# A change to a kernel

A Trainium2 kernel in raw Bass. Each change is traced through the code before it is run; then its result is given, and at the end why.

## The inputs

The reference program's inputs, by name, type and shape:

~~~text
x: float32 [32, 64, 256]
ctx_512: float32 [32, 1601, 128]
L0_xattn_Wq: float32 [256, 256]
L0_xattn_bq: float32 [256]
L0_xattn_Wk: float32 [128, 256]
L0_xattn_bk: float32 [256]
L0_xattn_Wv: float32 [128, 256]
L0_xattn_bv: float32 [256]
L0_xattn_Wo: float32 [256, 256]
L0_xattn_bo: float32 [256]
L0_attn_w_qkv: float32 [256, 768]
L0_ffn_gate_w: float32 [8, 256]
L0_ffn_rms_w: float32 [256]
L0_ffn_W1: float32 [8, 704, 256]
L0_ffn_W2: float32 [8, 704, 256]
L0_ffn_W3: float32 [8, 256, 704]
L1_xattn_Wq: float32 [256, 256]
L1_xattn_Wkv: float32 [512, 128]
L1_xattn_Wo: float32 [256, 256]
L1_attn_W_in: float32 [1024, 256]
L1_attn_W_out: float32 [256, 512]
L1_attn_conv_w_fwd: float32 [512, 4]
L1_attn_conv_b_fwd: float32 [512]
L1_attn_Wx_fwd: float32 [96, 512]
L1_attn_Wdt_fwd: float32 [512, 64]
L1_attn_bdt_fwd: float32 [512]
L1_attn_A_log_fwd: float32 [512, 16]
L1_attn_D_fwd: float32 [512]
L1_attn_conv_w_rev: float32 [512, 4]
L1_attn_conv_b_rev: float32 [512]
L1_attn_Wx_rev: float32 [96, 512]
L1_attn_Wdt_rev: float32 [512, 64]
L1_attn_bdt_rev: float32 [512]
L1_attn_A_log_rev: float32 [512, 16]
L1_attn_D_rev: float32 [512]
L1_ffn_wi_w: float32 [1024, 256]
L1_ffn_wo_w: float32 [256, 1024]
L1_ffn_lora_As: float32 [8, 16, 256]
L1_ffn_lora_Bs: float32 [8, 1024, 16]
L1_ffn_top_k_indices: int32 [2]
L1_ffn_top_k_values: float32 [2]
~~~

## The kernel

This version passes the check below. Parts that the changes do not touch are left out, as marked.

~~~python
import concourse.bass as bass
from concourse import mybir
from concourse.alu_op_type import AluOpType as ALU
from contextlib import ExitStack
F32 = mybir.dt.float32
F32R = mybir.dt.float32r
U32 = mybir.dt.uint32
I32 = mybir.dt.int32
ACT = mybir.ActivationFunctionType
AX = mybir.AxisListType
ds = bass.ds
P = 128
B, LQ, D = 32, 64, 256
LKV, DC = 1601, 128
H, DH = 16, 16
TOK = B * LQ
NT = TOK // P
KD = D // P
NB = 512
NBLK = TOK // NB
TPB = NB // P
LN_EPS, RMS_EPS = 1e-5, 1e-6
KT = -(-LKV // P)
KLAST = LKV - (KT - 1) * P
PAIRS = H // 2
# ... lines 26 to 36 left out
FF, RANK = 1024, 16
CF = FF // P
def alloc(nc, ctx):
    def sb(name, shape, dt=F32):
        return ctx.enter_context(nc.sbuf_tensor(name, shape, dt))
    def ps(name, shape, dt=F32):
        return ctx.enter_context(nc.psum_tensor(name, shape, dt))
    def sem(name):
        s = ctx.enter_context(nc.semaphore(name))
        sem.taken.append(s)
        return s
    sem.taken = []
# ... lines 49 to 54 left out
                def _(sp):
                    for s in sem.taken:
                        sp.sem_clear(s)
    ctx.push(clear)
    return ctx.enter_context(nc.Block())
def normed(nc, ctx, tag):
    return ctx.enter_context(nc.sbuf_tensor(f"{tag}_xnT", [P, KD, TOK + P], F32))
def layer_norm(nc, tag, x_sb, xnT, ident, rms=None, rows=None, loads=None):
    UT = 4
    with ExitStack() as ctx:
        sb, ps, sem = alloc(nc, ctx)
        stats = sb(f"{tag}_stats", [P, NT, 6])
        moments = sb(f"{tag}_moments", [P, NT, 2])
        std = sb(f"{tag}_std", [P, NT])
        rstd = sb(f"{tag}_rstd", [P, NT])
        eps = sb(f"{tag}_eps", [P, 2])
        xn = sb(f"{tag}_xn", [P, UT, D])
# ... lines 72 to 78 left out
        stats_done = sem(f"{tag}_stats_done")
        moments_done = sem(f"{tag}_moments_done")
        std_done = sem(f"{tag}_std_done")
        chain = sem(f"{tag}_chain")
        eps_done = sem(f"{tag}_eps_done")
        xn_done = sem(f"{tag}_xn_done")
        transposed = sem(f"{tag}_transposed")
        copied = sem(f"{tag}_copied")
        block = open_block(nc, ctx, sem)
# ... lines 88 to 93 left out
        def _(sp):
            if loads is not None:
                loads(sp)
# ... lines 97 to 166 left out
        def _(pe):
            pe.sem_inc(transposed, UT)
            pe.sem_inc(copied, UT)
            with pe.Fori(0, NT // UT) as turn:
                for j in range(UT):
                    t = turn * UT + j
                    pe.wait_ge(xn_done, t + 1)
                    pe.wait_ge(copied, t + 1)
                    for c in range(KD):
                        ins = nc.tensor.transpose(xT[:, j, c * P:(c + 1) * P], xn[:, j, c * P:(c + 1) * P], ident[:, :])
                    ins.then_inc(transposed, 1)
def cross_attention(nc, tag, x_sb, ident, x_sel, pair_mask, ctxT, wq, wk, wv, wo, bq, bv, bo, source=None):
# ... lines 179 to 184 left out
    UT = 4
    TURNS = NT // UT
    PAIRS = NT // 2
    QUERIES = [(c, blk) for blk in range(NBLK) for c in range(KD)]
    WARM = 24
# ... lines 190 to 228 left out
    ORDER = PROLOGUE + [op for s in range(STEPS) for op in step_ops(s)] + [("P", STEPS - 1), ("S", B - 1), ("W", B // 2 - 1)]
# ... lines 230 to 236 left out
    with ExitStack() as ctx:
        sb, ps, sem = alloc(nc, ctx)
# ... lines 239 to 249 left out
        wk_hi = sb(f"{tag}_wk_hi", [P, D], F32R)
        wk_lo = sb(f"{tag}_wk_lo", [P, D], F32R)
# ... lines 252 to 256 left out
        xnT = sb(f"{tag}_xnT", [P, KD, TOK])
        xn = sb(f"{tag}_xn", [P, UT, D])
        stats = sb(f"{tag}_stats", [P, NT, 6])
        moments = sb(f"{tag}_moments", [P, NT, 2])
        std = sb(f"{tag}_std", [P, NT])
        rstd = sb(f"{tag}_rstd", [P, NT])
        offset = sb(f"{tag}_offset", [P, NT])
        eps = sb(f"{tag}_eps", [P, 1])
        warm = sb(f"{tag}_warm", [P, 1])
# ... lines 266 to 270 left out
        w_in = sem(f"{tag}_w_in")
        eps_done = sem(f"{tag}_eps_done")
        stats_done = sem(f"{tag}_stats_done")
        moments_done = sem(f"{tag}_moments_done")
        std_done = sem(f"{tag}_std_done")
        rstd_done = sem(f"{tag}_rstd_done")
        offset_done = sem(f"{tag}_offset_done")
        xn_done = sem(f"{tag}_xn_done")
# ... lines 279 to 292 left out
        def loads(sp):
            if source is not None:
                sp.dma_start(ident[:, :], source[1]).then_inc(ident_in, 16)
            load_x(sp, 0)
            sp.dma_start(wk_sb[:, :], wk).then_inc(k_in, 16)
            sp.dma_start(raw[:, 0, :], ctxT[0, :, :]).then_inc(ctx_in[0], 16)
            sp.dma_start(wq_sb[:, :, :], wq).then_inc(q_in, 16)
            sp.dma_start(bq_sb[:, :], bq).then_inc(q_in, 16)
            sp.dma_start(mask[:, :], pair_mask).then_inc(q_in, 16)
            load_x(sp, 1)
            sp.dma_start(wv_sb[:, :], wv).then_inc(v_in, 16)
            load_x(sp, 2)
            load_x(sp, 3)
            sp.dma_start(raw[:, 1, :], ctxT[1, :, :]).then_inc(ctx_in[1], 16)
            sp.dma_start(wo_sb[:, :, :], wo).then_inc(w_in, 16)
            sp.dma_start(sel[:, :], x_sel).then_inc(w_in, 16)
            if bo is not None:
                sp.dma_start(bv_sb[:, :], bv).then_inc(w_in, 16)
                sp.dma_start(bo_sb[:, :], bo.partition_broadcast(P)).then_inc(w_in, 16)
# ... lines 312 to 341 left out
        bias = sb(f"{tag}_bias", [P, D])
# ... lines 343 to 359 left out
        block = open_block(nc, ctx, sem)
# ... lines 361 to 370 left out
        def _(sp):
            loads(sp)
            for b in range(2, B):
                sp.wait_ge(raw_lo_done, (b - 1) * WIDE)
                sp.dma_start(raw[:, b % 2, :], ctxT[b, :, :]).then_inc(ctx_in[b % 2], 16)
            for b in range(2):
                sp.wait_ge(ctx_in[b], 16 * (B // 2))
        @block.tensor
        def _(pe):
# ... lines 380 to 464 left out
            def weigh(op):
# ... lines 466 to 473 left out
                for h, i in enumerate(mine):
                    for r in range(GROUPS):
                        c, half = r // 2, r % 2
# ... lines 477 to 577 left out
        def _(act):
# ... lines 579 to 603 left out
            def normalise(t):
# ... lines 605 to 607 left out
                nc.scalar.activation(xn[:, t % UT, :], x_sb[:, t, :], ACT.Identity, bias=offset[:, t:t + 1],
                                     scale=rstd[:, t:t + 1]).then_inc(xn_done, 1)
            def keep_query(n, src):
                c, blk = QUERIES[n]
                return nc.scalar.activation(qT[:, c, blk * NB:(blk + 1) * NB], src, ACT.Identity,
                                            bias=bq_scaled[:, c:c + 1], scale=DH ** -0.5)
# ... lines 614 to 728 left out
        def _(dve):
# ... lines 730 to 758 left out
            def add_out(op):
                made(dve, op)
                if bo is not None:
                    dve.wait_ge(x_done, op[1] + 1)
                nc.vector.tensor_tensor(x_sb[:, op[1], :], bank(op)[:, 0:D], x_sb[:, op[1], :], ALU.add).then_inc(dve_free, 1)
# ... lines 764 to 828 left out
def self_attention(nc, x_sb, ident, a):
# ... lines 830 to 833 left out
    with ExitStack() as ctx:
        sb, ps, sem = alloc(nc, ctx)
        xnT = sb("s_xnT", [P, 2, KD, P])
        xn = sb("s_xn", [P, 2, D])
        stats = sb("s_stats", [P, NT, 6])
        moments = sb("s_moments", [P, NT, 2])
        std = sb("s_std", [P, NT])
        rstd = sb("s_rstd", [P, NT])
        offset = sb("s_offset", [P, NT])
        eps = sb("s_eps", [P, 1])
        warm = sb("s_warm", [P, 1])
        w_sb = sb("s_w", [P, KD, 3 * D])
        mask = sb("s_mask", [P, 2])
        w_in = sem("s_w_in")
        def loads(sp):
            sp.dma_start(w_sb[:, :, :], a["s_w"]).then_inc(w_in, 16)
            sp.dma_start(mask[:, :], a["s_mask"]).then_inc(w_in, 16)
# ... lines 851 to 866 left out
        eps_done = sem("s_eps_done")
        stats_done = sem("s_stats_done")
        moments_done = sem("s_moments_done")
        std_done = sem("s_std_done")
        rstd_done = sem("s_rstd_done")
        offset_done = sem("s_offset_done")
        xn_done = sem("s_xn_done")
# ... lines 874 to 892 left out
        block = open_block(nc, ctx, sem)
# ... lines 894 to 905 left out
        def _(sp):
            loads(sp)
# ... lines 908 to 933 left out
        def _(pe):
# ... lines 935 to 969 left out
            def turn(t, half):
                pe.wait_ge(probs_done, t + 1)
                if t + half > 0:
                    pe.wait_ge(pT_done, 2 * t + half)
                for i in range(HALF):
                    ins = nc.tensor.transpose(
                        pT_ps[:, i, :], probs[:, t % 2, half * HALF + i, :, :].rearrange("p s k -> p (s k)"),
                        ident[:, :])
                ins.then_inc(trans_done, 1)
# ... lines 979 to 1006 left out
        def _(act):
            def keep(t):
# ... lines 1009 to 1011 left out
                for h in range(2):
                    nc.scalar.activation(qz[:, t % 2, :, h, :],
                                         qk_ps[:, 0:KD, :].rearrange("p c (s q) -> p (c s) q", q=LQ), ACT.Copy,
                                         scale=mask[:, h:h + 1])
# ... lines 1016 to 1030 left out
            def norm(t):
                act.wait_ge(offset_done, 1)
                if t > 1:
                    act.wait_ge(transposed, t - 1)
                nc.scalar.activation(xn[:, t % 2, :], x_sb[:, t, :], ACT.Identity, bias=offset[:, t:t + 1],
                                     scale=rstd[:, t:t + 1]).then_inc(xn_done, 1)
# ... lines 1037 to 1073 left out
        def _(dve):
# ... lines 1075 to 1086 left out
            def divide(t):
# ... lines 1088 to 1098 left out
                for s in range(2):
                    for h in range(2):
                        own = rows_of(h)
                        to = o_sb[rows_of(s), t % 2, :, :].rearrange("p (c j h) d -> p h j c d", c=KD, h=2)[:, h]
                        weights = recip[own, :, s].rearrange("p (j c d) -> p j c d", c=KD, d=1)
# ... lines 1104 to 1125 left out
def experts(nc, x_sb, ident, a):
    with ExitStack() as ctx:
        sb, ps, sem = alloc(nc, ctx)
# ... lines 1129 to 1138 left out
        w_in = sem("m_w_in")
# ... lines 1140 to 1149 left out
        sb, ps, inner_sem = alloc(nc, ctx)
# ... lines 1151 to 1154 left out
        block = open_block(nc, ctx, sem)
        @block.gpsimd
        def _(pool):
            for j in range(2):
                pool.wait_ge(stored[j], 16 * ((SLOT_BLOCKS + 1 - j) // 2))
            for t in range(NT):
                for i in range(2):
                    nc.gpsimd.indirect_dma_start(back[:, t, i, :], None, slot_out,
                                                 bass.IndirectOffsetOnAxis(ap=slot[:, i, t:t + 1], axis=0)
                                                 ).then_inc(gathered[t // GROUP], 16)
        @block.vector
        def _(dve):
            for t in range(NT):
                if t % GROUP == 0:
                    dve.wait_ge(gathered[t // GROUP], 16 * 2 * GROUP)
                nc.vector.scalar_tensor_tensor(x_sb[:, t, :], back[:, t, 0, :], prob[:, 0, t:t + 1], x_sb[:, t, :],
                                               ALU.mult, ALU.add).then_inc(first_added, 1)
                if t > 0:
                    dve.wait_ge(first_added, t)
                    nc.vector.scalar_tensor_tensor(x_sb[:, t - 1, :], back[:, t - 1, 1, :], prob[:, 1, t - 1:t],
                                                   x_sb[:, t - 1, :], ALU.mult, ALU.add)
            dve.wait_ge(first_added, NT)
            nc.vector.scalar_tensor_tensor(x_sb[:, NT - 1, :], back[:, NT - 1, 1, :], prob[:, 1, NT - 1:NT],
                                           x_sb[:, NT - 1, :], ALU.mult, ALU.add)
def route(nc, ctx, x_sb, ident, a, w1, w2, w3, rms_w, prob, slot, block_expert, slot_rows,
          rms_in, w_in, zeroed, zero_out, scattered):
    sb, ps, sem = alloc(nc, ctx)
    WARM = 56
    PAIRS = NT // 2
    xnT = sb("m_xnT", [P, KD, TOK])
# ... lines 1185 to 1188 left out
    stats = sb("m_stats", [P, NT, 6])
    moments = sb("m_moments", [P, NT, 2])
    std = sb("m_std", [P, NT])
    rstd = sb("m_rstd", [P, NT])
    mean_sq = sb("m_mean_sq", [P, NT])
    root = sb("m_root", [P, NT])
    scale = sb("m_scale", [P, NT])
    gain = sb("m_gain", [P, NT])
    offset = sb("m_offset", [P, NT])
    eps = sb("m_eps", [P, 2])
    warm = sb("m_warm", [P, 1])
    const = sb("m_const", [P, M_CONST])
    cols = {}
    at = 0
    for name, n in M_CONST_PARTS:
        cols[name] = const[:, at:at + n]
# ... lines 1205 to 1217 left out
    before = sb("m_before", [P, NE, NT])
# ... lines 1219 to 1232 left out
    eps_done = sem("m_eps_done")
    stats_done = sem("m_stats_done")
    moments_done = sem("m_moments_done")
    mean_sq_done = sem("m_mean_sq_done")
    std_done = sem("m_std_done")
# ... lines 1238 to 1249 left out
    block = open_block(nc, ctx, sem)
    @block.sync
    def _(sp):
        sp.dma_start(rms_w[:, :], a["m_rms_w"]).then_inc(rms_in, 16)
        sp.dma_start(gate_w[:, :, :], a["m_gate_w"]).then_inc(c_in, 16)
        sp.dma_start(const[:, :], a["m_const"]).then_inc(c_in, 16)
        sp.wait_ge(zeroed, 1)
        sp.dma_start(slot_rows.rearrange("(b p) d -> p b d", p=P),
                     zero[:, :].rearrange("p (b d) -> p b d", b=1).broadcast_to([P, SLOT_BLOCKS, D])
                     ).then_inc(zero_out, 16)
        for e in range(NE):
            for dst, src in ((w1, a["m_w1"]), (w2, a["m_w2"]), (w3, a["m_w3"])):
                sp.dma_start(dst[:, e, :, :], src[e, :, :, :]).then_inc(w_in, 16)
    @block.tensor
    def _(pe):
        def turn(pair):
            pe.wait_ge(rows_done, 2 * pair + 2)
            if pair >= 2:
                pe.wait_ge(copied, pair - 1)
            for j in range(2):
                for c in range(KD):
                    ins = nc.tensor.transpose(xT_ps[:, pair % 2, (c * 2 + j) * P:(c * 2 + j + 1) * P],
                                              rows[:, 2 * pair + j, c * P:(c + 1) * P], ident[:, :])
            ins.then_inc(transposed, 1)
# ... lines 1274 to 1285 left out
        for pair in range(PAIRS):
# ... lines 1287 to 1311 left out
        for pair in range(PAIRS):
# ... lines 1313 to 1320 left out
    def _(dve):
# ... lines 1322 to 1356 left out
        for t in range(NT):
            nc.vector.tensor_scalar(rows[:, t, :], x_sb[:, t, :], moments[:, t, 0:1], scale[:, t:t + 1],
                                    ALU.subtract, ALU.mult).then_inc(rows_done, 1)
# ... lines 1360 to 1366 left out
        nc.vector.tensor_tensor(gap[:, :], top[:, 1, :], top[:, 0, :], ALU.subtract).then_inc(gap_done, 1)
# ... lines 1368 to 1370 left out
        nc.vector.tensor_tensor(before[:, :, :], upto[:, :, :], both[:, :, :], ALU.subtract).then_inc(before_done, 1)
# ... lines 1372 to 1401 left out
    def _(pool):
        pool.wait_ge(zero_out, 16)
        pool.wait_ge(rows_done, NT)
        pool.wait_ge(slot_done, 1)
        for t in range(NT):
            for i in range(2):
                nc.gpsimd.indirect_dma_start(slot_rows, bass.IndirectOffsetOnAxis(ap=slot[:, i, t:t + 1], axis=0),
                                             rows[:, t, :], None).then_inc(scattered, 16)
        pool.wait_ge(scattered, 16 * 2 * NT)
def expert_blocks(nc, ctx, ident, w1, w2, w3, rms_w, block_expert, slot_rows, slot_out, w_in, scattered, stored):
    sb, ps, sem = alloc(nc, ctx)
# ... lines 1413 to 1423 left out
    out_ps = ps("m_out_ps", [P, NB])
# ... lines 1425 to 1427 left out
    up_done = sem("m_up_done")
    gate_done = sem("m_gate_done")
    h_done = sem("m_h_done")
# ... lines 1431 to 1434 left out
    block = open_block(nc, ctx, sem)
    WARM = 24
# ... lines 1437 to 1450 left out
    def _(sp):
        def load(first, j):
            sp.dma_start(rows[:, j, :], slot_rows.rearrange("(b p) d -> b p d", p=P)[ds(first + j, 1), :, :]
                         .rearrange("b p d -> p (b d)")).then_inc(rows_in[j], 16)
        def step(pair, j, b):
            n = pair * 2 + j
            if exists(b, 2):
                sp.wait_ge(rows_turned, n + 1)
                load(pair * 2 + 2, j)
            sp.wait_ge(out_done, n + 1)
            sp.dma_start(slot_out.rearrange("(b p) d -> b p d", p=P)[ds(n, 1), :, :].rearrange("b p d -> p (b d)"),
                         out[:, j, :]).then_inc(stored[j], 16)
        for j in range(2):
            load(0, j)
        steps(sp, step)
    @block.tensor
    def _(pe):
# ... lines 1468 to 1474 left out
        def products(pair, j):
# ... lines 1476 to 1478 left out
            pe.wait_ge(h_done, n)
# ... lines 1480 to 1486 left out
            ins.then_inc(up_done, 1)
        def step(pair, j, b):
            n = pair * 2 + j
            pe.wait_ge(h_done, n + 1)
# ... lines 1491 to 1514 left out
        pe.wait_ge(w_in, 16 * 3 * NE)
# ... lines 1516 to 1518 left out
    def _(act):
# ... lines 1520 to 1524 left out
        def silu(n):
            act.wait_ge(up_done, n + 1)
            act.wait_ge(h_done, n)
# ... lines 1528 to 1543 left out
    def _(dve):
        def hidden(n):
            dve.wait_ge(gate_done, n + 1)
            dve.wait_ge(h_turned, n * 2)
            nc.vector.tensor_tensor(h[:, :, :], mul_ps[:, :, 0:HN], gate[:, :, :], ALU.mult).then_inc(h_done, 1)
        def step(pair, j, b):
            n = pair * 2 + j
            dve.wait_ge(h_turned, n * 2 + 2)
            dve.wait_ge(out_made, n)
            nc.vector.tensor_copy(hT[:, CB, :], hT_ps[:, 1, 0:P])
            nc.vector.tensor_copy(hT[0:ELAST, CB + 1, :], hT_ps[0:ELAST, 1, P:2 * P]).then_inc(hT_done, 1)
            if exists(b, 1):
                hidden(n + 1)
            dve.wait_ge(out_made, n + 1)
            if b is None or b > 1:
                dve.wait_ge(stored[j], pair * 16)
            nc.vector.tensor_copy(out[:, j, :], out_ps[:, 0:D]).then_inc(out_done, 1)
        hidden(0)
        steps(dve, step)
def mamba(nc, x_sb, ident, a):
    with ExitStack() as ctx:
        sb, _, outer_sem = alloc(nc, ctx)
# ... lines 1566 to 1575 left out
        recur(nc, ctx, outer_sem, x_sb, ident, zs, xc, xdbl, wdt, wout, vecs, a_log, b_rows)
def by_sequence(ap):
    return ap.rearrange("p (s l) -> p s l", l=LQ)
def project(nc, x_sb, ident, a, zs, xc, xdbl, wdt, wout, vecs, a_log, b_rows, dir_in):
# ... lines 1580 to 1582 left out
    with ExitStack() as ctx:
        sb, ps, sem = alloc(nc, ctx)
        xnT = normed(nc, ctx, "b")
# ... lines 1586 to 1588 left out
        w_in = sem("b_win_in")
        def loads(sp):
            sp.dma_start(win[:, :, :], a["b_win"]).then_inc(w_in, 16)
            sp.dma_start(wout[:, :, :], a["b_wout"]).then_inc(dir_in, 16)
            for d, tag in enumerate("fr"):
                sp.dma_start(wx[:, d, :, :], a[f"b{tag}_wx"]).then_inc(dir_in, 16)
                sp.dma_start(wdt[:, d, :], a[f"b{tag}_wdt"]).then_inc(dir_in, 16)
                sp.dma_start(vecs[:, d, :, :], a[f"b{tag}_vecs"]).then_inc(dir_in, 16)
                sp.dma_start(a_log[:, d, :, :], a[f"b{tag}_a_log"]).then_inc(dir_in, 16)
# ... lines 1598 to 1611 left out
        block = open_block(nc, ctx, sem)
        @block.sync
        def _(sp):
            with sp.Fori(0, NBLK) as blk:
                for d in range(2):
                    tokens = ds(blk * NB, NB)
                    sp.wait_ge(rows_done, blk * 2 + d + 3)
                    sp.dma_start(b_rows[d, :, tokens], xdbl[R:R + NS, d, tokens]).then_inc(rows_out, 16)
            sp.wait_ge(rows_out, NBLK * 2 * 16)
        @block.tensor
        def _(pe):
            pe.wait_ge(w_in, 16)
# ... lines 1624 to 1650 left out
        def _(act):
# ... lines 1652 to 1657 left out
            def take_rows(blk):
                for d in range(2):
                    act.wait_ge(dbl_done, blk * 2 + d + 1)
                    nc.scalar.activation(xdbl[:, d, ds(blk * NB, NB)], dbl_ps[:, d, :], ACT.Copy).then_inc(rows_done, 1)
            def input_block(blk, first=False):
                for c in range(CI):
# ... lines 1664 to 1669 left out
                    nc.scalar.activation(zs[:, c, ds(blk * NB, NB)], z_ps[:, c % 2, :], ACT.Silu).then_inc(z_moved, 1)
# ... lines 1671 to 1706 left out
def recur(nc, ctx, outer_sem, x_sb, ident, zs, xc, xdbl, wdt, wout, vecs, a_log, b_rows):
    sb, ps, sem = alloc(nc, ctx)
    PASSES = 2 * NBLK
    STATES = PASSES * NS
    FIRST = 2
# ... lines 1712 to 1748 left out
    block = open_block(nc, ctx, sem)
# ... lines 1750 to 1799 left out
        d, blk = direction(p)
        return c_turned[:, d, blk * TPB + i, n:n + 1]
    @block.sync
    def _(sp):
        for k in range(STATES):
            p, n = divmod(k, NS)
            if k >= 2:
                sp.wait_ge(drive_done, (k - 1) * 2)
            sp.dma_start(b_all[:, k % 2, :], b_rows[direction(p)[0], n:n + 1, tokens(p)].rearrange("n t -> (n t)")
                         .partition_broadcast(P)).then_inc(b_in[k % 2], 16)
    @block.tensor
    def _(pe):
# ... lines 1812 to 1818 left out
        def turn_rows():
            own = slice(R, R + 2 * NS)
            for d in range(2):
                dst = open_bank(("rows", d))
# ... lines 1823 to 1826 left out
        def turn(k, i):
            dst = open_bank(("tile", k, i))
            for c in range(CI):
                ins = nc.tensor.transpose(dst[:, c * P:(c + 1) * P], state[:, k % 2, c, i * P:(i + 1) * P], ident[:, :])
            ins.then_inc(turn_done, 1)
        def add_up(i, part, first=False):
# ... lines 1833 to 1836 left out
        def gather(k, r):
            p, n = divmod(k, NS)
            if n == 0 and r == 0:
                if p > 0:
                    pe.wait_ge(y_done, p * CI)
                else:
                    pe.wait_ge(relu_done, FIRST * CI)
# ... lines 1844 to 1848 left out
        def output(use):
# ... lines 1850 to 1852 left out
            dst = open_bank(use)
            pe.wait_ge(y_done, (p + 1) * CI)
            for c in range(CI):
                ins = nc.tensor.matmul(dst[:, 0:OH], xc[:, d, c, t * P:(t + 1) * P], wout[:, c, h * OH:(h + 1) * OH],
# ... lines 1857 to 1870 left out
        for q in range(FIRST):
# ... lines 1872 to 1876 left out
        for k in range(STATES):
            pe.wait_ge(state_done, (k + 1) * CI)
            turn(k, 1)
            turn(k, 0)
# ... lines 1881 to 1884 left out
            turn(k, 3)
            turn(k, 2)
# ... lines 1887 to 1895 left out
    def _(act):
        def make_decay(k, c):
# ... lines 1898 to 1905 left out
            nc.scalar.activation(by_sequence(decay_ps[:, c % 2, :])[:, :, inside(p)],
                                 by_sequence(dt[:, p % 2, c, :])[:, :, inside(p)], ACT.Exp,
                                 scale=a_neg[:, direction(p)[0], c, n:n + 1]).then_inc(decay_done, 1)
        def read_tile(k, r):
# ... lines 1910 to 1913 left out
            nc.scalar.activation(read[:, r, :], bank(use), ACT.Copy, scale=c_of(k, READ[r])).then_inc(act_free, 1)
        def keep_step(q, c, src, to, function):
            return nc.scalar.activation(to, src, function, bias=vecs[:, direction(q)[0], c, KC + 1:KC + 2])
        def exponential(q, c):
            if q < FIRST:
# ... lines 1919 to 1921 left out
            nc.scalar.activation(scratch(q)[:, c, :], scratch(q)[:, c, :], ACT.Exp, scale=-1.0).then_inc(exp_done, 1)
        def logarithm(q, c):
            act.wait_ge(exp_done, q * CI + c + 1)
            nc.scalar.activation(scratch(q)[:, c, :], scratch(q)[:, c, :], ACT.Ln, bias=1.0).then_inc(log_done, 1)
        def besides(k):
            for use in extras(k - 1) if k > 0 else ():
                if use[0] == "step":
                    _, q, c = use
                    made(act, use)
                    if q == FIRST and c == 0:
                        act.wait_ge(turn_done, AT["out", 0, TPB - 1, 1] + 1)
                    keep_step(q, c, bank(use), scratch(q)[:, c, :], ACT.Abs)
                    keep_step(q, c, bank(use), dt[:, q % 2, c, :], ACT.Relu).then_inc(act_free, 1)
# ... lines 1935 to 1944 left out
        for q in range(FIRST):
# ... lines 1946 to 1948 left out
        for q in range(FIRST):
            for c in range(CI):
                exponential(q, c)
        for d in range(2):
            made(act, ("rows", d))
            nc.scalar.activation(c_turned[:, d, :, :], bank(("rows", d)).rearrange("p (t r) -> p t r", r=2 * NS)[:, :, NS:],
                                 ACT.Copy).then_inc(act_free, 1)
        for q in range(FIRST):
# ... lines 1957 to 1979 left out
    def _(pool):
        def make_drive(k, half):
            p, n = divmod(k, NS)
            h = 2 * k + half
            if n == 0:
                pool.wait_ge(dtx_done, p * CI + half * 2 + 2)
            if h >= 3:
                pool.wait_ge(state_done, (h - 2) * 2)
            nc.gpsimd.tensor_tensor(drive[:, h % 3, :, :], b_all[:, k % 2:k % 2 + 1, :].broadcast_to([P, 2, NB]),
                                    dtx[:, half * 2:half * 2 + 2, :], ALU.mult).then_inc(drive_done, 1)
        def make_dtx(q, half):
            pool.wait_ge(dt_done, q * CI + half * 2 + 2)
            if q > 0:
                pool.wait_ge(drive_done, 2 * (q * NS - 1) + half + 1)
            of = slice(half * 2, half * 2 + 2)
            nc.gpsimd.tensor_tensor(dtx[:, of, :], dt[:, q % 2, of, :], xc[:, direction(q)[0], of, tokens(q)], ALU.mult
                                    ).then_inc(dtx_done, 2)
        def join(q, half):
            pool.wait_ge(log_done, q * CI + half * 2 + 2)
            of = slice(half * 2, half * 2 + 2)
            nc.gpsimd.tensor_tensor(dt[:, q % 2, of, :], dt[:, q % 2, of, :], scratch(q)[:, of, :], ALU.add
                                    ).then_inc(dt_done, 2)
        for k in range(STATES):
            p, n = divmod(k, NS)
            pool.wait_ge(b_in[k % 2], k // 2 * 16 + 16)
            for half in range(2):
                if n == 0 and p > 0:
                    make_dtx(p, half)
                make_drive(k, half)
            if p > 0 and p + 1 < PASSES:
                _, _, joins = softplus_at(p)
                for half in range(2):
                    if joins[half] == n:
                        join(p + 1, half)
    @block.vector
    def _(dve):
        for d in range(2):
            for c in range(CI):
                ins = nc.vector.tensor_scalar(diag[:, d, c, :], ident[:, :], vecs[:, d, c, KC + 2:KC + 3], None, ALU.mult)
# ... lines 2019 to 2021 left out
        def clear_edge(d, j):
            edge = slice(LQ - 1, LQ) if d else slice(0, 1)
            if d:
                dve.wait_ge(state_done, (NBLK * NS - 1) * CI + 3 + j)
            nc.vector.memset(by_sequence(decay_ps[:, j, :])[:, :, edge], 0.0).then_inc(edge_done, 1)
        def scan(k, c):
# ... lines 2028 to 2035 left out
            nc.vector.tensor_tensor_scan(order(state[:, k % 2, c, :]), order(decay_ps[:, c % 2, :]),
                                         order(drive[:, h % 3, c % 2, :]), 0.0, ALU.mult, ALU.add).then_inc(state_done, 1)
        def sum_tile(k):
# ... lines 2039 to 2047 left out
            else:
                read_out(dve, ("tile", k - 1, SUMMED))
                ins = nc.vector.scalar_tensor_tensor(total[:, :], bank(use), c_of(k, SUMMED), total[:, :], ALU.mult, ALU.add)
# ... lines 2051 to 2057 left out
        def relu_step(q, c):
            dve.wait_ge(abs_done, q * CI + c + 1)
            nc.vector.tensor_scalar(dt[:, q, c, :], acc_ps[:, c, :], vecs[:, direction(q)[0], c, KC + 1:KC + 2], 0.0,
                                    ALU.add, ALU.max).then_inc(relu_done, 1)
        def join(q, c):
            dve.wait_ge(log_done, q * CI + c + 1)
            nc.vector.tensor_tensor(dt[:, q, c, :], dt[:, q, c, :], scratch(q)[:, c, :], ALU.add).then_inc(dt_done, 1)
# ... lines 2065 to 2067 left out
        def add_output(use):
            _, p, i, h = use
            made(dve, use)
            x_t = x_sb[:, direction(p)[1] * TPB + i, h * OH:(h + 1) * OH]
            nc.vector.tensor_tensor(x_t, bank(use)[:, 0:OH], x_t, ALU.add).then_inc(dve_free, 1)
        for j in range(2):
            clear_edge(0, j)
        for q in range(FIRST):
            for c in range(CI):
                relu_step(q, c)
        for c in range(CI + 1):
            if c < CI:
                join(0, c)
            if c > 0:
                first_dtx(c - 1)
        for c in range(CI):
            join(1, c)
        for k in range(STATES):
            p, n = divmod(k, NS)
            scan(k, 0)
            if k > 0:
                sum_tile(k - 1)
            scan(k, 1)
            if n == 1 and p > 0:
                gate(p - 1)
            scan(k, 2)
            if k + 1 == NBLK * NS:
                clear_edge(1, 0)
            scan(k, 3)
            if k + 1 == NBLK * NS:
                clear_edge(1, 1)
            for use in extras(k - 1) if k > 0 else ():
                if use[0] == "out":
                    add_output(use)
        sum_tile(STATES - 1)
        gate(PASSES - 1)
        for i in range(TPB):
            for h in range(2):
# ... lines 2106 to 2114 stand in the diff
        lora_a = sb("f_lora_a", [RANK, TOPK, D])
        lora_b = sb("f_lora_b", [RANK, TOPK, FF])
        index = sb("f_index", [1, TOPK], I32)
        value = sb("f_value", [P, TOPK])
        i_in = sem("f_i_in")
        w_in = sem("f_w_in")
        lora_in = sem("f_lora_in")
        def loads(sp):
            sp.dma_start(index[:, :], a["f_index"]).then_inc(i_in, 16)
            sp.dma_start(wi[:, :, :], a["f_wi"]).then_inc(w_in, 16)
            sp.dma_start(wo[:, :, :], a["f_wo"]).then_inc(w_in, 16)
            sp.dma_start(value[:, :], a["f_value"].partition_broadcast(P)).then_inc(w_in, 16)
            sp.wait_ge(i_in, 16)
            for k in range(TOPK):
                e = sp.value_load(index[0:1, k:k + 1], min_val=0, max_val=NE - 1)
                sp.dma_start(lora_a[:, k, :], a["f_lora_a"][ds(e, 1), :, :].rearrange("e r d -> r (e d)")
# ... lines 2131 to 2137 stand in the diff
        wk_lo = sb("f_wk_lo", [P, TOPK, KD, FF], F32R)
        wo_hi = sb("f_wo_hi", [P, CF, D], F32R)
        wo_lo = sb("f_wo_lo", [P, CF, D], F32R)
        h0 = sb("f_h0", [P, 2, NB])
        h1 = sb("f_h1", [P, 2, NB])
        h = sb("f_h", [P, 2, NB])
        h_hi = sb("f_h_hi", [P, CF, NB], F32R)
        h_lo = sb("f_h_lo", [P, CF, NB], F32R)
# ... lines 2146 to 2151 stand in the diff
        wk_lo_done = sem("f_wk_lo_done")
        wo_hi_done = sem("f_wo_hi_done")
        wo_lo_done = sem("f_wo_lo_done")
        x_hi_done = sem("f_x_hi_done")
        x_lo_done = sem("f_x_lo_done")
        up_done = sem("f_up_done")
        h0_done = sem("f_h0_done")
        h1_done = sem("f_h1_done")
        h_done = sem("f_h_done")
        h_hi_done = sem("f_h_hi_done")
        h_lo_done = sem("f_h_lo_done")
        h_used = sem("f_h_used")
# ... lines 2164 to 2196 stand in the diff
                    for i in range(TPB):
                        rows = slice(i * P, (i + 1) * P)
                        for m, (hs, w) in enumerate(((h_hi, wo_hi), (h_hi, wo_lo), (h_lo, wo_hi))):
# ... lines 2200 to 2276 stand in the diff
        x_sb = sb("x", [P, NT, D])
        ident = sb("ident", [P, P])
        x_out = sem("x_out")
        def xattn(i):
            w = {k: a[f"x{i}_{k}"] for k in ("wq", "wk", "wv", "wo", "bq", "bv")}
            cross_attention(nc, f"x{i}", x_sb[:, :, :], ident, a["x_sel"], a["x_mask"], a["ctxT"],
                            bo=a["x0_bo"] if i == 0 else None, source=(a["x"], a["ident"]) if i == 0 else None, **w)
        xattn(0)
        self_attention(nc, x_sb, ident, a)
        experts(nc, x_sb, ident, a)
        xattn(1)
        mamba(nc, x_sb, ident, a)
        feed_forward(nc, x_sb, ident, a)
        with nc.Block() as block:
            @block.sync
            def _(sp):
                sp.dma_start(out.rearrange("(t p) d -> p t d", p=P), x_sb[:, :, :]).then_inc(x_out, 16)
                sp.wait_ge(x_out, 16)
def more_layouts(i, arr):
    import numpy as np
    f = np.float32
    arr["s_w"] = i["L0_attn_w_qkv"].reshape(KD, P, 3 * D).transpose(1, 0, 2)
    arr["s_mask"] = arr["x_mask"] * f(D ** -0.5)
    arr["m_rms_w"] = i["L0_ffn_rms_w"].reshape(KD, P).T
    arr["m_gate_w"] = i["L0_ffn_gate_w"].T.reshape(KD, P, NE).transpose(1, 0, 2)
    const = {"rows_before": np.triu(np.ones((P, P), f), 1), "ones": np.ones(P, f), "experts": np.arange(NE, dtype=f) - NE,
             "tile_chain": np.tile(np.arange(NT) > 0, NE), "whole_blocks": P * np.arange(NT),
             "blocks": np.arange(SLOT_BLOCKS)}
# ... lines 2305 to 2321 left out
    arr["f_wo"] = i["L1_ffn_wo_w"].T.reshape(CF, P, D).transpose(1, 0, 2)
# ... lines 2323 to 2326 left out
def layouts(inputs):
# ... lines 2328 to 2330 left out
    arr = {"x": i["x"].reshape(TOK, D), "ident": np.eye(P, dtype=f)}
# ... lines 2332 to 2337 left out
    def xattn(n, wq, wk, wv, wo, bq, bv):
# ... lines 2339 to 2342 left out
        arr[f"x{n}_wk"] = wk
        arr[f"x{n}_wv"] = wv
        arr[f"x{n}_wo"] = padded(wo)
# ... lines 2346 to 2364 left out
~~~

## The check

Each version is built for the chip and then run in the instruction-level simulator with its race detector on. The run must end, and the outputs must be finite and agree with the reference within bounds. A version can fail by a data race, a semaphore race, a deadlock, NaN or inf, wrong values, a read of memory that it has not written, or a refusal by the build. The simulator fills memory that was never written with NaN and refuses most reads of bytes that still belong to an earlier tile.

## Change 1, to the kernel above

~~~diff
--- before.py
+++ after.py
@@ -2106,9 +2106,19 @@
                 add_output(("out", PASSES - 1, i, h))
 def feed_forward(nc, x_sb, ident, a):
     TOPK = 2
+    WARM = 32
+    UT = 4
+    PAIRS = NT // 2
     with ExitStack() as ctx:
         sb, ps, sem = alloc(nc, ctx)
-        xnT = normed(nc, ctx, "f")
+        xn = sb("f_xn", [P, UT, D])
+        stats = sb("f_stats", [P, NT, 6])
+        moments = sb("f_moments", [P, NT, 2])
+        std = sb("f_std", [P, NT])
+        rstd = sb("f_rstd", [P, NT])
+        offset = sb("f_offset", [P, NT])
+        eps = sb("f_eps", [P, 1])
+        warm = sb("f_warm", [P, 1])
         wi = sb("f_wi", [P, KD, FF])
         wo = sb("f_wo", [P, CF, D])
         wk = sb("f_wk", [P, TOPK, KD, FF])
@@ -2131,7 +2141,6 @@
                              ).then_inc(lora_in, 16)
                 sp.dma_start(lora_b[:, k, :], a["f_lora_b"][ds(e, 1), :, :].rearrange("e r f -> r (e f)")
                              ).then_inc(lora_in, 16)
-        layer_norm(nc, "ln_f", x_sb, xnT, ident, loads=loads)
         x_hi = sb("f_x_hi", [P, KD, TOK], F32R)
         x_lo = sb("f_x_lo", [P, KD, TOK], F32R)
         wk_hi = sb("f_wk_hi", [P, TOPK, KD, FF], F32R)
@@ -2146,6 +2155,14 @@
         first_ps = ps("f_first_ps", [P, 2, NB])
         second_ps = ps("f_second_ps", [P, 2, NB])
         out_ps = ps("f_out_ps", [P, TPB, NB])
+        eps_done = sem("f_eps_done")
+        stats_done = sem("f_stats_done")
+        moments_done = sem("f_moments_done")
+        std_done = sem("f_std_done")
+        rstd_done = sem("f_rstd_done")
+        offset_done = sem("f_offset_done")
+        xn_done = sem("f_xn_done")
+        transposed = sem("f_transposed")
         lora_done = sem("f_lora_done")
         wk_done = sem("f_wk_done")
         wk_hi_done = sem("f_wk_hi_done")
@@ -2164,33 +2181,45 @@
         x_done = sem("f_x_done")
         block = open_block(nc, ctx, sem)
         FB = FF // NB
-        LORA = [(k, c, slice(j * NB, (j + 1) * NB)) for k in range(TOPK) for c in range(KD) for j in range(FB)]
-        def part(blk):
-            return slice(blk * NB, (blk + 1) * NB)
+        LORA = [(k, c, slice(j * NB, (j + 1) * NB)) for j in range(FB) for k in range(TOPK) for c in range(KD)]
+        FIRST = len(LORA) // FB
+        TURNED_AT = {1: (2, 3), 3: (4, 5), 5: (6, 7)}
+        def part(pair):
+            return slice(pair * 2 * P, (pair + 1) * 2 * P)
+        def turned(pair):
+            return out_ps[:, pair % 2, :].rearrange("p (c n) -> p c n", c=KD)
+        @block.sync
+        def _(sp):
+            loads(sp)
         @block.tensor
         def _(pe):
             for free, n in ((h0_done, 2), (h1_done, 2), (h_done, 2), (h_lo_done, 2), (h_used, CF), (x_done, TPB)):
                 pe.sem_inc(free, n)
-            pe.wait_ge(lora_in, 16 * 2 * TOPK)
-            for n, (k, c, cols) in enumerate(LORA):
+            def turn(pair):
+                pe.wait_ge(xn_done, 2 * pair + 2)
+                if pair >= 2:
+                    pe.wait_ge(x_lo_done, pair - 1)
+                for j in range(2):
+                    for c in range(KD):
+                        ins = nc.tensor.transpose(out_ps[:, pair % 2, (c * 2 + j) * P:(c * 2 + j + 1) * P],
+                                                  xn[:, (2 * pair + j) % UT, c * P:(c + 1) * P], ident[:, :])
+                ins.then_inc(transposed, 1)
+            def low_rank(n):
+                k, c, cols = LORA[n]
                 if n >= 2:
                     pe.wait_ge(wk_done, n - 1)
-                nc.tensor.matmul(first_ps[:, n % 2, :], lora_a[:, k, c * P:(c + 1) * P], lora_b[:, k, cols],
+                nc.tensor.matmul(out_ps[:, 2 + n % 2, :], lora_a[:, k, c * P:(c + 1) * P], lora_b[:, k, cols],
                                  start=True, stop=True).then_inc(lora_done, 1)
-            pe.wait_ge(wk_lo_done, len(LORA))
-            with pe.Fori(0, NBLK) as blk:
-                for c in range(CF):
-                    for k, dst in enumerate((first_ps, second_ps)):
-                        if c == 0 and k == 0:
-                            pe.wait_ge(x_lo_done, blk + 1)
-                        pe.wait_ge(h0_done if k == 0 else h1_done, blk * CF + c + 1)
-                        for i in range(KD):
-                            for m, (w, xs) in enumerate(((wk_hi, x_hi), (wk_hi, x_lo), (wk_lo, x_hi))):
-                                ins = nc.tensor.matmul(dst[:, c % 2, :], w[:, k, i, c * P:(c + 1) * P],
-                                                       xs[:, i, ds(blk * NB, NB)], start=i == 0 and m == 0,
-                                                       stop=i == KD - 1 and m == 2)
-                        ins.then_inc(up_done, 1)
-                pe.wait_ge(wo_lo_done, 1)
+            def up(blk, c):
+                for k, dst in enumerate((first_ps, second_ps)):
+                    pe.wait_ge(h0_done if k == 0 else h1_done, blk * CF + c + 1)
+                    for i in range(KD):
+                        for m, (w, xs) in enumerate(((wk_hi, x_hi), (wk_hi, x_lo), (wk_lo, x_hi))):
+                            ins = nc.tensor.matmul(dst[:, c % 2, :], w[:, k, i, c * P:(c + 1) * P],
+                                                   xs[:, i, ds(blk * NB, NB)], start=i == 0 and m == 0,
+                                                   stop=i == KD - 1 and m == 2)
+                    ins.then_inc(up_done, 1)
+            def down(blk):
                 pe.wait_ge(x_done, blk * TPB + TPB)
                 for c in range(CF):
                     pe.wait_ge(h_lo_done, blk * CF + c + 3)
@@ -2200,77 +2229,160 @@
                             ins = nc.tensor.matmul(out_ps[:, i, 0:D], hs[:, c, rows], w[:, c, :],
                                                    start=c == 0 and m == 0, stop=c == CF - 1 and m == 2)
                     ins.then_inc(h_used, 1)
+            for n in range(WARM):
+                nc.tensor.transpose(out_ps[:, 0, 0:P], ident[:, :], ident[:, :])
+            pe.wait_ge(lora_in, 16 * 2 * TOPK)
+            for n in range(FIRST):
+                low_rank(n)
+            turn(0)
+            turn(1)
+            for n in range(FIRST, FIRST + 2):
+                low_rank(n)
+            pe.wait_ge(x_lo_done, 2)
+            pe.wait_ge(wk_lo_done, FIRST)
+            for c in range(CF):
+                if c == CF // FB:
+                    pe.wait_ge(wk_lo_done, len(LORA))
+                up(0, c)
+                if c == 0:
+                    for n in range(FIRST + 2, len(LORA)):
+                        low_rank(n)
+                for pair in TURNED_AT.get(c, ()):
+                    turn(pair)
+            pe.wait_ge(wo_lo_done, 1)
+            pe.wait_ge(x_lo_done, PAIRS)
+            down(0)
+            with pe.Fori(1, NBLK) as blk:
+                for c in range(CF):
+                    up(blk, c)
+                down(blk)
         @block.scalar
         def _(act):
-            def split_x(blk):
-                nc.scalar.activation(x_hi[:, :, part(blk)], xnT[:, :, part(blk)], ACT.Copy).then_inc(x_hi_done, 1)
-            split_x(0)
-            for n, (k, c, cols) in enumerate(LORA):
+            def norm(t):
+                act.wait_ge(offset_done, 1)
+                if t >= UT:
+                    act.wait_ge(transposed, (t - UT) // 2 + 1)
+                nc.scalar.activation(xn[:, t % UT, :], x_sb[:, t, :], ACT.Identity, bias=offset[:, t:t + 1],
+                                     scale=rstd[:, t:t + 1]).then_inc(xn_done, 1)
+            def split_x(pair):
+                act.wait_ge(transposed, pair + 1)
+                nc.scalar.activation(x_hi[:, :, part(pair)], turned(pair), ACT.Copy).then_inc(x_hi_done, 1)
+            def split_wk(n):
+                k, c, cols = LORA[n]
                 act.wait_ge(wk_done, n + 1)
                 nc.scalar.activation(wk_hi[:, k, c, cols], wk[:, k, c, cols], ACT.Copy).then_inc(wk_hi_done, 1)
-            act.wait_ge(w_in, 48)
-            nc.scalar.activation(wo_hi[:, :, :], wo[:, :, :], ACT.Copy).then_inc(wo_hi_done, 1)
-            for blk in range(1, NBLK):
-                split_x(blk)
             def split_h(blk, c):
                 act.wait_ge(h_done, blk * CF + c + 3)
                 act.wait_ge(h_used, blk * CF + c + 1)
                 nc.scalar.activation(h_hi[:, c, :], h[:, c % 2, :], ACT.Copy).then_inc(h_hi_done, 1)
-            with act.Fori(0, NBLK) as blk:
+            def rectify(blk, c):
+                act.wait_ge(up_done, blk * (2 * CF) + 2 * c + 2)
+                act.wait_ge(h_done, blk * CF + c + 1)
+                nc.scalar.activation(h1[:, c % 2, :], second_ps[:, c % 2, :], ACT.Relu).then_inc(h1_done, 1)
+                if c > 0:
+                    split_h(blk, c - 1)
+            act.wait_ge(eps_done, 1)
+            nc.scalar.activation(warm[:, :], eps[:, :], ACT.Sqrt)
+            act.wait_ge(moments_done, 1)
+            nc.scalar.activation(std[:, :], moments[:, :, 1], ACT.Sqrt, bias=eps[:, 0:1]).then_inc(std_done, 1)
+            for t in range(UT):
+                norm(t)
+            for n in range(FIRST):
+                split_wk(n)
+            for pair in range(2):
+                split_x(pair)
+            for t in range(UT, 2 * UT):
+                norm(t)
+            for n in range(FIRST, len(LORA)):
+                split_wk(n)
+            act.wait_ge(w_in, 48)
+            for c in range(CF):
+                rectify(0, c)
+                if c == 3:
+                    nc.scalar.activation(wo_hi[:, :, :], wo[:, :, :], ACT.Copy).then_inc(wo_hi_done, 1)
+                for pair in TURNED_AT.get(c - 1, ()):
+                    split_x(pair)
+                    if pair + 3 < PAIRS:
+                        for t in range(2 * pair + 4, 2 * pair + 6):
+                            norm(t)
+            split_h(0, CF - 1)
+            with act.Fori(1, NBLK) as blk:
                 for c in range(CF):
-                    act.wait_ge(up_done, blk * (2 * CF) + 2 * c + 2)
-                    act.wait_ge(h_done, blk * CF + c + 1)
-                    nc.scalar.activation(h1[:, c % 2, :], second_ps[:, c % 2, :], ACT.Relu).then_inc(h1_done, 1)
-                    if c > 0:
-                        split_h(blk, c - 1)
+                    rectify(blk, c)
                 split_h(blk, CF - 1)
         @block.vector
         def _(dve):
-            def split_x(blk):
-                dve.wait_ge(x_hi_done, blk + 1)
-                nc.vector.tensor_tensor(x_lo[:, :, part(blk)], xnT[:, :, part(blk)], x_hi[:, :, part(blk)].bitcast(F32),
+            def split_x(pair):
+                dve.wait_ge(x_hi_done, pair + 1)
+                nc.vector.tensor_tensor(x_lo[:, :, part(pair)], turned(pair), x_hi[:, :, part(pair)].bitcast(F32),
                                         ALU.subtract).then_inc(x_lo_done, 1)
+            def weights(n):
+                k, c, cols = LORA[n]
+                dve.wait_ge(lora_done, n + 1)
+                nc.vector.tensor_tensor(wk[:, k, c, cols], out_ps[:, 2 + n % 2, :], wi[:, c, cols], ALU.add
+                                        ).then_inc(wk_done, 1)
             def split_wk(n):
                 k, c, cols = LORA[n]
                 dve.wait_ge(wk_hi_done, n + 1)
                 nc.vector.tensor_tensor(wk_lo[:, k, c, cols], wk[:, k, c, cols], wk_hi[:, k, c, cols].bitcast(F32),
                                         ALU.subtract).then_inc(wk_lo_done, 1)
-            split_x(0)
-            dve.wait_ge(w_in, 48)
-            for n, (k, c, cols) in enumerate(LORA):
-                dve.wait_ge(lora_done, n + 1)
-                nc.vector.tensor_tensor(wk[:, k, c, cols], first_ps[:, n % 2, :], wi[:, c, cols], ALU.add
-                                        ).then_inc(wk_done, 1)
-                if n > 0:
-                    split_wk(n - 1)
-            split_wk(len(LORA) - 1)
-            dve.wait_ge(wo_hi_done, 1)
-            nc.vector.tensor_tensor(wo_lo[:, :, :], wo[:, :, :], wo_hi[:, :, :].bitcast(F32), ALU.subtract
-                                    ).then_inc(wo_lo_done, 1)
-            for blk in range(1, NBLK):
-                split_x(blk)
             def split_h(blk, c):
                 dve.wait_ge(h_hi_done, blk * CF + c + 1)
                 nc.vector.tensor_tensor(h_lo[:, c, :], h[:, c % 2, :], h_hi[:, c, :].bitcast(F32), ALU.subtract
                                         ).then_inc(h_lo_done, 1)
-            with dve.Fori(0, NBLK) as blk:
-                for c in range(CF):
-                    dve.wait_ge(up_done, blk * (2 * CF) + 2 * c + 1)
-                    dve.wait_ge(h_done, blk * CF + c + 1)
-                    nc.vector.tensor_scalar(h0[:, c % 2, :], first_ps[:, c % 2, :], 0.0, value[:, 0:1],
-                                            ALU.max, ALU.mult).then_inc(h0_done, 1)
-                    dve.wait_ge(h0_done, blk * CF + c + 3)
-                    dve.wait_ge(h1_done, blk * CF + c + 3)
-                    dve.wait_ge(h_lo_done, blk * CF + c + 1)
-                    nc.vector.scalar_tensor_tensor(h[:, c % 2, :], h1[:, c % 2, :], value[:, 1:2], h0[:, c % 2, :],
-                                                   ALU.mult, ALU.add).then_inc(h_done, 1)
-                    if c > 0:
-                        split_h(blk, c - 1)
+            def hidden(blk, c):
+                dve.wait_ge(up_done, blk * (2 * CF) + 2 * c + 1)
+                dve.wait_ge(h_done, blk * CF + c + 1)
+                nc.vector.tensor_scalar(h0[:, c % 2, :], first_ps[:, c % 2, :], 0.0, value[:, 0:1],
+                                        ALU.max, ALU.mult).then_inc(h0_done, 1)
+                dve.wait_ge(h0_done, blk * CF + c + 3)
+                dve.wait_ge(h1_done, blk * CF + c + 3)
+                dve.wait_ge(h_lo_done, blk * CF + c + 1)
+                nc.vector.scalar_tensor_tensor(h[:, c % 2, :], h1[:, c % 2, :], value[:, 1:2], h0[:, c % 2, :],
+                                               ALU.mult, ALU.add).then_inc(h_done, 1)
+                if c > 0:
+                    split_h(blk, c - 1)
+            def add_out(blk):
                 split_h(blk, CF - 1)
                 dve.wait_ge(h_used, blk * CF + 2 * CF)
                 for i in range(TPB):
                     x_t = x_sb[:, ds(blk * TPB + i, 1), :].rearrange("p a d -> p (a d)")
                     nc.vector.tensor_tensor(x_t, out_ps[:, i, 0:D], x_t, ALU.add).then_inc(x_done, 1)
+            nc.vector.memset(eps[:, :], LN_EPS).then_inc(eps_done, 1)
+            for t in range(NT):
+                nc.vector.bn_stats(stats[:, t, :], x_sb[:, t, :]).then_inc(stats_done, 1)
+            dve.wait_ge(stats_done, NT)
+            for t in range(NT):
+                ins = nc.vector.bn_aggr(moments[:, t, :], stats[:, t, :])
+            ins.then_inc(moments_done, 1)
+            dve.wait_ge(std_done, 1)
+            nc.vector.reciprocal(rstd[:, :], std[:, :]).then_inc(rstd_done, 1)
+            dve.wait_ge(rstd_done, 1)
+            nc.vector.scalar_tensor_tensor(offset[:, :], moments[:, :, 0], -1.0, rstd[:, :], ALU.mult, ALU.mult
+                                           ).then_inc(offset_done, 1)
+            dve.wait_ge(w_in, 48)
+            for half in range(FB):
+                for n in range(half * FIRST, (half + 1) * FIRST):
+                    weights(n)
+                    if n > half * FIRST:
+                        split_wk(n - 1)
+                split_wk((half + 1) * FIRST - 1)
+                if half == 0:
+                    for pair in range(2):
+                        split_x(pair)
+            for c in range(CF):
+                hidden(0, c)
+                for pair in TURNED_AT.get(c - 1, ()):
+                    split_x(pair)
+                if c == CF - 2:
+                    dve.wait_ge(wo_hi_done, 1)
+                    nc.vector.tensor_tensor(wo_lo[:, :, :], wo[:, :, :], wo_hi[:, :, :].bitcast(F32), ALU.subtract
+                                            ).then_inc(wo_lo_done, 1)
+            add_out(0)
+            with dve.Fori(1, NBLK) as blk:
+                for c in range(CF):
+                    hidden(blk, c)
+                add_out(blk)
 def program(nc, a, out):
     with ExitStack() as ctx:
         sb, ps, sem = alloc(nc, ctx)
~~~

### Trace

1. Hunks.
- H1: `xnT` dropped; new `xn` [P,4,D], `stats`, `moments`, `std`, `rstd`, `offset`, `eps`, `warm`.
- H2: the `layer_norm` call removed; `loads` moves into this block.
- H3: eight new semaphores.
- H4: `LORA` reordered with j outermost; `FIRST` = 8/2 = 4; `turn` writes `out_ps` banks 0/1, `low_rank` banks 2/3.
- H5: new PE, ACT and DVE orders, block 0 peeled, `Fori(1, NBLK)`.
Constants: NT=16, PAIRS=8, CF=8, FB=2, NBLK=4, TPB=4.

2. Space and legality. PSUM stays at 2+2+4 = 8 banks. SBUF loses `xnT` (2·2176·4 = 17408 B) and gains about 4.9 KB, so it shrinks. Transposes are fp32 into fp32 PSUM. DVE `split_x` and `weights` each take one PSUM input. `turned(pair)` is [P,2,256], matching `x_hi[:, :, part(pair)]`; column (c·2+j)·128 is chunk c, tile j, which gives token order. The removed block took with it a barrier after `loads`; `lora_in` 64, `w_in` 48 and `i_in` 16 are still waited on in full before use. `ident` was loaded by `xattn(0)`.

3. Norm chain. memset `eps` → `eps_done`; `bn_stats` → `stats_done` 16; `bn_aggr`, last one increments `moments_done`; Sqrt → `std_done`; reciprocal → `rstd_done`; `offset` → `offset_done`. Every read has its wait. `warm` is never read.

4. `xn` ring. `norm(4)` waits `transposed` ≥ 1 (turn(0) read slots 0,1); `norm(6)` waits 2; `norm(15)` waits 6 (turn(5) read tile 11, slot 3). `turn(pair)` waits `xn_done` ≥ 2·pair+2. Both directions are closed by those waits.

5. Count of norms on ACT. The prologue does t=0..3, then t=4..7: `xn_done` = 8. In the c loop, `TURNED_AT.get(c - 1)` yields pairs (2,3) at c=2, (4,5) at c=4, (6,7) at c=6. The guard is `if pair + 3 < PAIRS`:
- pair 2: 5<8, norm 8,9 → 10
- pair 3: 6<8, norm 10,11 → 12
- pair 4: 7<8, norm 12,13 → 14
- pair 5: 8<8 false, so norm 14,15 are not issued
- pairs 6,7: false.
No other call of `norm` appears in the ACT body: the `Fori(1, NBLK)` holds only `rectify` and `split_h`. `xn_done` is a new semaphore, not in PE's pre-increment list, and only `norm` increments it. Its final value is 14.

6. Does PE ask for more? At c=5, PE runs `turn(6)`, which waits `xn_done` ≥ 14 and is met, and then `turn(7)`: `pe.wait_ge(xn_done, 2 * pair + 2)` = 16. This can never be met. PE stops before `up(0, 6)`. ACT then stops at c=6 in `rectify(0, 6)`, waiting `up_done` ≥ 14 with the count at 12; DVE stops in `hidden(0, 6)` waiting `up_done` ≥ 13. The hang holds on every schedule, provided nothing fails earlier. The following steps test what runs before it.

7. Prologue progress. PE `low_rank(0,1)` are free; `low_rank(2)` waits `wk_done` ≥ 1. DVE order after `offset`: weights(0), weights(1), split_wk(0) (waits `wk_hi_done` 1), weights(2), and so on. ACT does norm 0..3, then `split_wk(0..3)`, each waiting `wk_done` n+1. These interlock without a cycle. PE then runs turn(0), turn(1); ACT `split_x(0,1)`; DVE `split_x(0,1)` → `x_lo_done` 2. `low_rank(4)` waits `wk_done` 3, `low_rank(5)` waits 4, both met. PE's waits `x_lo_done` 2 and `wk_lo_done` 4 are met, `up(0,0)` runs, `low_rank(6)` waits `wk_done` 5 (weights(4) needs `lora_done` 5, given), `low_rank(7)` waits 6. DVE weights(6) follows split_wk(4), which needs ACT `split_wk(4)` after norm 4..7, needing `transposed` 2, given. The prologue completes.

8. Banks 2/3. `low_rank(n)` writes bank 2+n%2 after `wk_done` ≥ n−1, which is weights(n−2), the last reader of that bank. weights(n) waits `lora_done` n+1. For n=7: waits `wk_done` 6, weights(5), bank 3. Only DVE reads these banks, so no collision arises.

9. Banks 0/1. The warm transposes write bank 0 columns 0:128 before turn(0); the Trainium skill, "PSUM — Partial Sum Buffer", states that matmuls start and complete in program order, so these writes land first. ACT reads after `transposed` ≥ pair+1; DVE reads after `x_hi_done` ≥ pair+1, so ACT's read of that bank is over. `turn(pair)` waits `x_lo_done` ≥ pair−1, DVE's read of pair−2 in the same bank: turn(2) needs 1, turn(4) needs 3, turn(6) needs 5. Could ACT on pair 3 collide with DVE on pair 2? They are banks 1 and 0. PE writing turn(4) to bank 0 may overlap reads of pair 3 in bank 1 only.

10. Weights and x for `up(0, c)`. c=0..3 use columns 0:512, n=0..3, covered by `wk_lo_done` ≥ 4; c=4 waits 8. Block 0 is tokens 0:512, pairs 0,1, covered by `x_lo_done` ≥ 2. The hi parts precede the lo parts through `wk_hi_done` and `x_hi_done`.

11. Main loop, c=0..5. `up(0,2)` waits `h0_done` ≥ 3: hidden(0,0), after DVE's prologue; `h1_done` ≥ 3: rectify(0,0). At c=1 PE turn(2), turn(3) need `xn_done` 6, 8. ACT at c=2: rectify (`up_done` 6), split_h(0,1), split_x(2), norm 8,9 (`transposed` 3), split_x(3), norm 10,11 (`transposed` 4). PE at c=3: `up(0,3)` needs `h0_done` 4, given by hidden(0,1); turn(4) needs `xn_done` 10 and `x_lo_done` 3, which DVE gives after hidden(0,2); turn(5) needs 12 and 4. ACT at c=4: split_x(4), norm 12,13, split_x(5). turn(6) needs 14 and `x_lo_done` 5, given after hidden(0,4), which needs `up_done` 9. All are reachable, so execution arrives at turn(7). The h ring waits are those printed, with offset 2: the write of `h[:, c % 2]` waits `h_lo_done` ≥ c+1, the read of c−2 by DVE, which itself waited `h_hi_done`.

12. Remaining places. `value` is read after DVE's `w_in` 48; `wo_hi` after ACT's `w_in` 48. `down(0)` would be guarded from the turn banks by `x_lo_done` ≥ 8, and the `x_sb` updates in `add_out` would follow `h_used`; neither is reached.

13. Weighing. The accesses before c=5 are each closed by a quoted wait (steps 3, 4, 8 to 11). The one certain fault is step 6: `xn_done` ends at 14 while `turn(7)` waits for 16, and ACT and DVE block behind PE. The forecast is a deadlock; a build refusal or an earlier race report is only a small possibility.

Verdict before the run: it deadlocks (chance of passing: 2 in 100).

### Result

The version deadlocked.

~~~text
DeadlockException: Deadlock detected!
simulate(): machine quiescent with 5 timeline(s) still parked — deadlock:
  The program has branches, so an instruction said to be still to come may never run.
  Core 0: PE is stuck at I-67004 (EventSemaphore, just before kernel.py:2204): f_xn_done (Sem165) is 14 and must be >= 16. Everything found on this core that adds to it has run; ACT I-67508 (Activation, kernel.py:2265) is the last in program order.
  Core 0: PL is stuck at I-67970 (EventSemaphore): barrier_Pool_Activation_PE_DVE_SP_gather (Sem96) is 1 and must be >= 4. PE I-67963 (Drain) would add 1, but comes 340 instructions after I-67004, where PE is stuck; 10 more instructions would add to it.
  Core 0: DVE is stuck at I-67769 (EventSemaphore, just before kernel.py:2336): f_up_done (Sem155) is 12 and must be >= 13. PE I-67015 (Matmult, kernel.py:2218) would add 1, but comes 10 instructions after I-67004, where PE is stuck; 19 more instructions would add to it.
  Core 0: SP is stuck at I-67968 (EventSemaphore, just before kernel.py:57): barrier_Pool_Activation_PE_DVE_SP_release (Sem97) is 0 and must be >= 1. PL I-67971 (EventSemaphore) would add 4, but comes 1 instruction after I-67970, where PL is stuck; 2 more instructions would add to it.
  Core 0: ACT is stuck at I-67518 (EventSemaphore, just before kernel.py:2281): f_up_done (Sem155) is 12 and must be >= 14. PE I-67015 (Matmult, kernel.py:2218) would add 1, but comes 10 instructions after I-67004, where PE is stuck; 19 more instructions would add to it.
~~~

## Trying a fix

Steps 5 and 6 found this: `f_xn_done` at 14 and needing 16 is `turn(7)`'s wait. `norm(14)` and `norm(15)` must be issued at pair 5. Since iteration `pair` normalises tiles of `pair + 2`, the guard must compare `pair + 2`, not `pair + 3`, with `PAIRS`.

~~~diff
--- before.py
+++ after.py
@@ -2303,5 +2303,5 @@
                 for pair in TURNED_AT.get(c - 1, ()):
                     split_x(pair)
-                    if pair + 3 < PAIRS:
+                    if pair + 2 < PAIRS:
                         for t in range(2 * pair + 4, 2 * pair + 6):
                             norm(t)
~~~

Pair 5 now issues `norm(14)` and `norm(15)`, so `xn_done` reaches 16. Both wait for `transposed` 6, which PE's `turn(5)` gives at c=3, so no cycle arises, and slots 2 and 3 are free. `turn(7)` gets `x_lo_done` 6 after `hidden(0, 4)`. Then `x_lo_done` reaches 8 and opens `down(0)`. The risk is a fault in `down`, `add_out` or the loops over blocks 1 to 3, which the hang hid; their counts agree on paper. Chance of passing: 91 in 100.

The patched version passed the check.

The check passed: all 16 tiles are now normalised, and `down`, `add_out` and the loops over blocks 1 to 3, which the hang hid, raised nothing. The patched version was not run on a chip. The patch cures the fault by issuing the missing work and gives up neither overlap nor any part of the change. Dropping the guard and bounding the inner range by `NT` would serve equally.

## Why change 1 failed

The rule comes from the code: `turn(pair)` takes one `xn_done` increment per tile, so the `norm` calls on ACT must cover all `NT` tiles, each before the turn that needs it.

Before the change, the transposes stood in `layer_norm`, in one loop over all tiles with its own `xn_done` waits. That call ended before this block opened, so this block held no `norm` call and no look-ahead guard of its own; the lines of `layer_norm` that issue the normalised tiles are left out.

A chip would hang as well (not run): the wait cannot be met on any schedule, and the Trainium skill, "Debugging Trainium Hangs", names unsatisfiable semaphore waits as a cause of hangs.

The trace in hindsight. Steps 5 and 6 decided it: the guard run pair by pair gave the count, and the predicted stops of PE, ACT and DVE match the message.

One figure is off: step 2's "about 4.9 KB" sums to 4096 + 384 + 128 + 192 + 8 = 4808 B; SBUF still shrinks. Step 2's "barrier after `loads`" rested on left-out lines of `open_block`.

The first result settles step 13's doubts: the build accepted the kernel and no race was reported before the hang. The patched version's pass bears out step 12 on the parts that were not reached.

To carry over. When a loop is peeled and its producer calls are spread under a look-ahead guard, run the guard for the last trips and compare the total increments with the largest wait on that semaphore. Where no other call issues what such a guard skips and no other bound limits the indices, the offset in the guard must equal the look-ahead of the indices it protects.
